# A change to a kernel

A Trainium2 kernel in Tile. Each change is traced through the code before it is run; then its result is given, and at the end why.

## The inputs

From the reference program:

~~~python
kernel_name = 'mk_cond_resid_d1_seqx_r2_c37050'
_drawn_inputs = setup_inputs
def setup_inputs(seed: int=0):
    np.random.seed(seed)
    _w = jnp.asarray
    def _rec_inputs():
        import jax
        import jax.numpy as jnp
        _rk = jax.random.key(seed)
        x = 7.22e-05 + 1 * jax.random.normal(jax.random.fold_in(_rk, 1), (8, 512, 1024), jnp.float32)
        _lenS = 512 - jax.random.randint(jax.random.fold_in(_rk, 7), (8,), 0, max(1, 512 // 4) + 1, jnp.int32)
        _lenS2 = 512 - jax.random.randint(jax.random.fold_in(_rk, 8), (8,), 0, max(1, 512 // 4) + 1, jnp.int32)
        cond_2048 = jax.random.bernoulli(jax.random.fold_in(_rk, 11), 0.5063, (8, 1024)).astype(jnp.float32)
        return (x, cond_2048)
    x, cond_2048 = _rec_inputs()
    def _L0_cond_setup():
        import jax, jax.numpy as jnp
        import numpy as np
        NH = 8
        NEG = -1e+30
        key = jax.random.key(seed)
        k1, k2, k3, k4 = jax.random.split(key, 4)
        B, D, T = (4, 512, 1024)
        x = jax.random.normal(k1, (B, D, T), dtype=jnp.float32)
        mask = jax.random.randint(k2, (B, T), 0, 2).astype(jnp.float32)
        lim = float(np.sqrt(6.0 / (D + D)))
        Wq = jax.random.uniform(k3, (D, D), dtype=jnp.float32, minval=-lim, maxval=lim)
        Wo = jax.random.uniform(k4, (D, D), dtype=jnp.float32, minval=-lim, maxval=lim)
        return {'x': x, 'mask': mask, 'Wq': Wq, 'Wo': Wo}
    _L0_cond_all = _L0_cond_setup()
    _L0_cond_in = {k: v for k, v in _L0_cond_all.items() if k in ('Wq', 'Wo')}
    del _L0_cond_all
    return {'x': x, 'cond_2048': cond_2048, 'L0_cond_Wq': _L0_cond_in['Wq'], 'L0_cond_Wo': _L0_cond_in['Wo']}
def setup_inputs(seed=0):
    import zlib
    import numpy as np
    out = dict(_drawn_inputs(seed))
    spreads = {}
    factors = {}
    for name, (base, spread) in spreads.items():
        noise = np.random.default_rng([zlib.crc32(name.encode()), seed]).standard_normal(out[name].shape)
        drawn = base * np.exp(spread * noise) if base else spread * noise
        out[name] = jnp.asarray(drawn.astype(out[name].dtype))
    for name, factor in factors.items():
        out[name] = (out[name] * factor).astype(out[name].dtype)
    return out
~~~

## The kernel

This version passes the check below. Parts that the changes do not touch are left out, as marked.

~~~python
import math
from collections import defaultdict, deque
from contextlib import ExitStack
import concourse.bass as bass
import concourse.tile as tile
from concourse import mybir
from concourse.masks import make_identity
from concourse._compat import with_exitstack
F32 = mybir.dt.float32
I32 = mybir.dt.int32
AF = mybir.ActivationFunctionType
ALU = mybir.AluOpType
AX = mybir.AxisListType
PSUM = bass.MemoryType.PSUM
DRAM = bass.MemoryType.DRAM
NH = 8
NEG = -1e30
BIG = 3.0e38
Q = 32
SHORT = 536
LONG = 576
TINY = 1e-26
@with_exitstack
def attention_of_all_tokens(ctx, tc, x, mask, out, ident, wqT, woT):
    nc = tc.nc
    B, D, T = x.shape
    P = 128
    DK = D // NH
    SCALE = 1.0 / math.sqrt(DK)
    ND = D // P
    NT = T // P
    NB = 512
    NN = T // NB
    G = NB // P
    A = P // Q
    sb = ctx.enter_context(tc.tile_pool(name="gsb", bufs=2))
    ps = ctx.enter_context(tc.tile_pool(name="gps", bufs=2, space=PSUM))
    dr = ctx.enter_context(tc.tile_pool(name="gdr", bufs=2, space=DRAM))
    def bank(name):
        return ps.tile([P, NB], F32, tag="t", name=name, bufs=4)
    xs, cqs, ncs, npens = {}, {}, {}, {}
    def load_batch(b):
        xs[b] = []
        for c in range(ND):
            xt = sb.tile([P, T], F32, tag="x", name=f"x_{b}_{c}", bufs=ND)
            nc.sync.dma_start(xt, x[b, c * P : (c + 1) * P, :])
            xs[b].append(xt)
    def load_mask(b):
        cq = sb.tile([P, NT], F32, tag="cq", name=f"cq_{b}")
        with nc.allow_non_contiguous_dma(reason="a column of the mask"):
            nc.sync.dma_start(cq, mask[b].rearrange("(t p) -> p t", p=P))
        n = sb.tile([P, NB], F32, tag="nc", name=f"nc_{b}")
# ... lines 53 to 58 left out
        npen = sb.tile([P, T], F32, tag="npen", name=f"npen_{b}")
# ... lines 60 to 63 left out
    def prep_tasks(b, pr):
        nm = f"{b}_{pr}"
        qT = sb.tile([P, T], F32, tag="qT", name=f"qT_{nm}", bufs=1)
        def project(n):
# ... lines 68 to 80 left out
            for h in range(2):
                rows = slice(h * DK, (h + 1) * DK)
                q2 = sb.tile([P, T], F32, tag="q2", name=f"q2_{nm}_{h}", bufs=3)
# ... lines 84 to 86 left out
                k2 = sb.tile([P, NB], F32, tag="k2", name=f"k2_{nm}_{h}", bufs=3)
                nc.gpsimd.tensor_tensor(k2, q2[:, 0:NB], ncs[b], ALU.mult)
                q2s[b, pr, h], k2s[b, pr, h] = q2, k2
        def values():
            v = sb.tile([P, T], F32, tag="v", name=f"v_{nm}", bufs=1)
            nc.vector.transpose(
                v.rearrange("p (j b) -> p b j", j=Q), qT.rearrange("p (b j) -> p b j", j=Q)
            )
            vds[b, pr] = dr.tile([P, T], F32, tag="vd", name=f"vd_{nm}", bufs=3)
            nc.sync.dma_start(vds[b, pr], v)
        return [lambda n=n: project(n) for n in range(NN)] + [values]
    vds = {}
    def spread(b, pr, h):
        if (b, pr) not in vds:
            return
        v4 = sb.tile([P, DK, T // Q], F32, tag="v4", name=f"v4_{b}_{pr}_{h}", bufs=2)
        for a in range(A):
            nc.sync.dma_start(
                v4[a * Q : (a + 1) * Q, :, :].rearrange("i (d j) b -> i d (j b)", d=2),
                vds[b, pr][h * DK : (h + 1) * DK, :].rearrange("(d i) n -> i d n", i=Q),
            )
        v4s[b, pr, h] = v4
    es, rs, sums, ris, tes, rbs, cTs, avs = {}, {}, {}, {}, {}, {}, {}, {}
    def scores(u):
        b, pr, h, c = u
        nm = "%d_%d_%d_%d" % u
        q2, k2 = q2s[b, pr, h], k2s[b, pr, h]
        s = ps.tile([P, T], F32, tag="s", name=f"s_{nm}")
# ... lines 115 to 123 left out
        if c == 0:
            sums[b, pr, h] = sb.tile([P, NT], F32, tag="sum", name=f"sum_{nm}")
            rs[b, pr, h] = sb.tile([P, T // Q, NT, Q], F32, tag="r", name=f"r_{nm}")
        e = sb.tile([P, T], F32, tag="e", name=f"e_{nm}", bufs=3)
        least = sb.tile([P, 1], F32, tag="least", name=f"least_{nm}", bufs=4)
        nc.vector.tensor_tensor_reduce(
            e, s, npens[b], cqs[b][:, c : c + 1], BIG, ALU.add, ALU.min, least
        )
        nc.scalar.activation(
# ... lines 133 to 135 left out
    def turn(u):
        b, pr, h, c = u
        nc.vector.transpose(
            rs[b, pr, h][:, :, c, :], es.pop(u).rearrange("p (b j) -> p b j", j=Q)
        )
    def invert(head):
        ris[head] = sb.tile([P, NT], F32, tag="ri", name="ri_%d_%d_%d" % head)
        nc.vector.reciprocal(ris[head], sums.pop(head))
    def shares(head):
        b, pr, h = head
# ... lines 146 to 149 left out
        rt = sb.tile([NT, P], F32, tag="rt", name=f"rt_{nm}")
        nc.scalar.copy(rt, pt[:NT, :P])
        row = dr.tile([NT, P], F32, tag="row", name=f"row_{nm}")
        nc.sync.dma_start(row, rt)
        if h == 0:
            rbs[b, pr] = sb.tile([P, T], F32, tag="rb", name=f"rb_{nm}", bufs=1)
# ... lines 156 to 159 left out
    def attend(head, part):
        b, pr, h = head
# ... lines 162 to 166 left out
        for g in range(part * A // 2, (part + 1) * A // 2):
            for t in range(NT):
                m = t % 2
                for a in range(A):
                    nc.tensor.matmul(
                        av[a][m * DK : (m + 1) * DK, 0 : NT * Q],
                        v4[a * Q : (a + 1) * Q, :, A * t + g],
                        r[a * Q : (a + 1) * Q, A * t + g, :, :].rearrange("p c j -> p (c j)"),
                        start=(g == 0 and t < 2),
                        stop=(g == A - 1 and t >= NT - 2),
                    )
        if part == 0:
            return
        rows = slice(h * DK, (h + 1) * DK)
        if h == 0:
            tes[b, pr] = [
                sb.tile([P, NT, A, Q], F32, tag=f"te{m}", name=f"te{m}_{nm}", bufs=1)
                for m in range(2)
            ]
            cTs[b, pr] = [
                sb.tile([P, NB], F32, tag="cT", name=f"cT_{nm}_{n}", bufs=10) for n in range(NN)
# ... lines 188 to 197 left out
        for n in range(NN):
# ... lines 199 to 204 left out
            )
        if h == 1 and pr == ND - 1:
            outs.extend(lambda ec=ec, n=n: output(b, ec, n) for n in range(NN) for ec in range(ND))
    def output(b, ec, n):
        nm = f"{b}_{ec}_{n}"
        cols = slice(n * NB, (n + 1) * NB)
        xr = sb.tile([P, NB], F32, tag="xr", name=f"xr_{nm}")
# ... lines 212 to 221 left out
        o = sb.tile([P, NB], F32, tag="o", name=f"o_{nm}")
# ... lines 223 to 228 left out
    with tc.manual_schedule():
# ... lines 230 to 236 left out
        for i in range(len(heads) + 1):
            head = heads[i] if i < len(heads) else None
            before = heads[i - 1] if i else None
            if head:
                b, pr, h = head
                if h == 0:
                    nxt = order.index((b, pr)) + 1
                    if nxt < len(order):
                        preps.extend(prep_tasks(*order[nxt]))
                elif pr == ND - 2 and b + 1 < B:
                    load_batch(b + 1)
                    load_mask(b + 1)
            for s in range(NT // 2):
                for c in (2 * s, 2 * s + 1):
                    if head:
                        scores((*head, c))
                    if last:
                        turn(last)
                        if last[3] == NT - 1:
                            invert(last[:3])
                    last = (*head, c) if head else None
                if s in (1, 2) and before:
                    attend(before, s - 1)
                    if s == 2 and order.index(before[:2]) + 1 < len(order):
                        spread(*order[order.index(before[:2]) + 1], before[2])
                if s in (0, 3):
                    if preps:
                        preps.popleft()()
                    if outs and not (head and head[2] == 0):
                        outs.popleft()()
                if s == 0 and before:
                    shares(before)
        while outs:
            outs.popleft()()
def attention_of_kept_tokens(ctx, tc, x, mask, wq, wo, out, ident, wqT, woT, verdict, flag):
    nc = tc.nc
    B, D, T = x.shape
    P = 128
    DK = D // NH
    SCALE = 1.0 / math.sqrt(DK)
    ND = D // P
    NT = T // P
    NB = 512
    NN = T // NB
    G = NB // P
    A = P // Q
    NQ = 4
    NC = -(-LONG // P)
    LAST = NC - 1
    LP = LAST * P
    W = NC * P
    assert LP < SHORT < LONG == LP + DK and DK == P // 2
    NK = KH = END = 0
    sizes, places = [], []
    heads = [slice(h * DK, (h + 1) * DK) for h in range(2)]
    def fit_to(n):
        nonlocal NK, KH, END
        NK, KH, END = n, n // 2, n - LP
        assert max(Q, END) in (Q, DK)
        sizes[:] = [P] * LAST + [END]
        places[:] = [slice(END + c * P, END + (c + 1) * P) for c in range(LAST)] + [slice(0, END)]
    sb = ctx.enter_context(tc.tile_pool(name="fsb", bufs=2))
    ps = ctx.enter_context(tc.tile_pool(name="fps", bufs=2, space=PSUM))
    dr = ctx.enter_context(tc.tile_pool(name="fdr", bufs=2, space=DRAM))
    keep = ctx.enter_context(tc.tile_pool(name="keep", bufs=1))
    quadrant = keep.tile([P, A], F32, name="quadrant")
    within = keep.tile([P, Q], F32, name="within")
    key = keep.tile([P, NC], F32, name="key")
    kept = keep.tile([P, B], F32, name="kept")
    origin = keep.tile([P, B, NT], I32, name="origin")
    placed = keep.tile([P, B, NT], F32, name="placed")
    block_origin = keep.tile([P, NT], I32, name="block_origin")
    pads = keep.tile([P, B, NC], F32, name="pads")
    pens = keep.tile([P, B, NC], F32, name="pens")
    blanks = keep.tile([P, B, NC], F32, name="blanks")
    low = keep.tile([P, 2, LAST], F32, name="low")
    lowest = keep.tile([P, DK], F32, name="lowest")
    sums = [keep.tile([P, 2, NC], F32, name=f"sums_{i}") for i in range(2)]
    ris = [keep.tile([P, Q], F32, name=f"ris_{i}") for i in range(2)]
    homes = [keep.tile([B * NT, P], F32, name=f"home_{i}") for i in range(2)]
    seen = {}
    ranks = dr.tile([B * NT, P], F32, name="ranks", bufs=1)
    rows_of_x = [dr.tile([T + 1, D], F32, name=f"xd_{b}", bufs=1) for b in range(B)]
    def bank(name, tag="t"):
        return ps.tile([P, NB], F32, tag=tag, name=name, bufs=2)
    weights = {}
    xs, xbars, xmeans, xins, xcs, searches = {}, {}, {}, {}, {}, {}
    stores = [[], []]
    def load_piece(b, r, d, queue=None):
        if r == 0 and d == 0:
            xs[b] = []
        if d == 0:
            xs[b].append(sb.tile([P, ND, NB], F32, tag="x", name=f"x_{b}_{r}", bufs=NN))
        rows = x[b, d * P : (d + 1) * P, r * NB : (r + 1) * NB]
        (queue or nc.sync).dma_start(xs[b][r][:, d, :], rows)
    def turn_first(i):
        n = T // NQ
        if i == 0:
            seen["xt"] = sb.tile([P, D // Q, T // A], F32, tag="whole", name="xt_0", bufs=1)
        xt = seen["xt"].rearrange("p k n -> p (k n)").rearrange("p (k c) -> p k c", c=P)
        xt = xt[:, i * n // Q : (i + 1) * n // Q, :]
        r, at = divmod(i * n, NB)
        nc.vector.transpose(
            xt.rearrange("p k (d f) -> p k d f", d=ND),
            xs[0][r][:, :, at : at + n].rearrange("p d (k t) -> p k d t", t=Q),
        )
        for a in range(A):
            rows = rows_of_x[0][:T, a * P : (a + 1) * P]
            to = rows.rearrange("(a k t) c -> a t k c", a=A, t=Q)[i]
            (nc.sync, nc.gpsimd)[a % 2].dma_start(to, xt[a * Q : (a + 1) * Q, :, :])
    def turn(b, i):
        n = T // NQ
        r, at = divmod(i * n, NB)
        xt = sb.tile([P, n // Q, P], F32, tag="xt", name=f"xt_{b}_{i}", bufs=2)
        nc.vector.transpose(
            xt.rearrange("p k (d f) -> p k d f", d=ND),
            xs[b][r][:, :, at : at + n].rearrange("p d (k t) -> p k d t", t=Q),
        )
        def store():
            for a in range(A):
                rows = rows_of_x[b][:T, a * P : (a + 1) * P]
                if b < B - 1:
                    to = rows.rearrange("(k a t) c -> a t k c", a=A, t=Q)[i]
                else:
                    to = rows.rearrange("(a k t) c -> a t k c", a=A, t=Q)[i]
                nc.sync.dma_start(to, xt[a * Q : (a + 1) * Q, :, :])
        stores[1].append(store)
    def end_rows(b, queue=None):
        (queue or nc.gpsimd).dma_start(
            rows_of_x[b][T, :].rearrange("(a f) -> a f", a=Q), seen["zero"]
        )
    def add_features(b, i):
        r, d = divmod(i, ND)
        if i == 0:
            xbars[b] = (sb if b else keep).tile([P, ND, NN], F32, tag=f"xbar_{min(b, 1)}", name=f"xbar_{b}")
        junk = sb.tile([P, NB], F32, tag="junka", name=f"junka_{b}_{i}", bufs=1)
        nc.scalar.activation(junk, xs[b][r][:, d, :], AF.Copy, accum_out=xbars[b][:, d, r : r + 1])
    def mean_of(b):
        total = sb.tile([P, ND], F32, tag="total", name=f"total_{b}")
        nc.vector.tensor_tensor(total, xbars[b][:, :, 0], xbars[b][:, :, 1], ALU.add)
        xmeans[b] = sb.tile([P, ND, A], F32, tag="mean", name=f"mean_{b}")
        nc.vector.tensor_tensor(
            xmeans[b],
            total.unsqueeze(2).to_broadcast([P, ND, A]),
            quadrant.unsqueeze(1).to_broadcast([P, ND, A]),
            ALU.mult,
        )
    def place_ranks(b):
        rank = sb.tile([P, T], F32, tag="rank", name=f"rank_{b}", bufs=1)
        found = sb.tile([P, NC], F32, tag="found", name=f"found_{b}")
        if b:
            source = sb.tile([P, NC], I32, tag="source", name=f"source_{b}")
        else:
            source = keep.tile([P, NC], I32, name="source_0")
        searches[b] = rank, found, source
    def load_ranks(b, queue=None):
        place_ranks(b)
        (queue or nc.sync).dma_start(
            searches[b][0],
            ranks[b * NT : (b + 1) * NT, :].rearrange("c p -> (c p)").partition_broadcast(P),
        )
    def search(b, i):
        rank, found, source = searches[b]
        junk = sb.tile([P, T], F32, tag="junk", name=f"junk_{b}_{i}", bufs=1)
        col = slice(i, i + 1)
        n = T - i * P
        nc.vector.tensor_scalar(
            junk[:, :n], rank[:, i * P :], key[:, col], 0.0, ALU.is_le, ALU.add, accum_out=found[:, col]
        )
        nc.vector.tensor_scalar(source[:, col], found[:, col], float(i * P), None, ALU.add)
    def wait_for_values(pair):
        tick = sb.tile([1, 2], F32, tag="tick", name="tick_%d_%d" % pair)
        nc.gpsimd.tensor_copy(tick, vs[pair][0:1, 0, DK - 1 : DK + 1])
    def gather(b, i):
        n = sizes[i]
        if i == 0:
            xins[b] = []
        xin = sb.tile([P, D], F32, tag="xin", name=f"xin_{b}_{i}", bufs=NC)
        nc.gpsimd.indirect_dma_start(
            out=xin[:n, :],
            out_offset=None,
            in_=rows_of_x[b],
            in_offset=bass.IndirectOffsetOnAxis(ap=searches[b][2][:n, i : i + 1], axis=0),
        )
        xins[b].append(xin)
    def collect(b, i, tag="t", copy=None):
        n = sizes[i]
        xin = xins[b][i]
        pt = bank(f"xc_{b}_{i}", tag)
        for d in range(ND):
            nc.tensor.transpose(
                pt[:, d * n : (d + 1) * n], xin[:n, d * P : (d + 1) * P], ident[:n, :n]
            )
        (copy or nc.vector.tensor_copy)(
            xcs[b][:, :, i * P : i * P + n],
            pt[:, : ND * n].rearrange("p (d n) -> p d n", d=ND),
        )
    def put_mean(b):
        xcs[b] = sb.tile([P, ND, NK + 1], F32, tag="xc", name=f"xc_{b}", bufs=2)
        pm = bank(f"mean_{b}")
        for d in range(ND):
            nc.tensor.matmul(
                pm[d * Q : (d + 1) * Q, :A], within, xmeans[b][:, d, :], start=True, stop=True
            )
        nc.vector.tensor_scalar(xcs[b][:, :, NK], pm[:, :A], 1.0 / T, None, ALU.mult)
    qTs, qms, vs, tops, biases, shares = {}, {}, {}, {}, {}, {}
    pqs = {}
    def place_queries(pair, tag="t"):
        b, pr = pair
        span = max(Q, END)
        n = NK + -(-(W - NK) // span) * span
        qTs[pair] = sb.tile([P, n], F32, tag="qT", name=f"qT_{b}_{pr}", bufs=2)
        pqs[pair] = [bank(f"pq_{b}_{pr}_{hf}", tag) for hf in range(2)]
    def project_first(pair):
        b, pr = pair
        place_queries(pair)
        for hf in range(2):
            n = KH + hf
            for d in range(ND):
                nc.tensor.matmul(
                    pqs[pair][hf][:, :n],
                    wqT[:, d, pr * P : (pr + 1) * P],
                    xcs[b][:, d, hf * KH : hf * KH + n],
                    start=(d == 0),
                    stop=(d == ND - 1),
                )
        take_queries(pair)
    def project(pair, cross, tag="t"):
        b, pr = pair
        if not cross:
            place_queries(pair, tag)
        for d in range(ND):
            for r in range(2):
                rows = slice(r * DK, (r + 1) * DK)
                hf = r ^ cross
                n = KH + hf
                for h in range(2):
                    at = pr * P + h * DK
                    mm = nc.tensor.matmul(
                        pqs[pair][hf][heads[h], :n],
                        wqT[rows, d, at : at + DK],
                        xcs[b][rows, d, hf * KH : hf * KH + n],
                        start=(not cross and d == 0),
                        stop=(cross == 1 and d == ND - 1),
                    )
                    if cross:
                        pass_gate(mm)
        if cross:
            take_queries(pair)
    def take_queries(pair):
        b, pr = pair
        qT = qTs[pair]
        lo, hi = pqs.pop(pair)
        note(nc.scalar.copy(qT[:, :KH], lo[:, :KH]))
        nc.vector.tensor_copy(qT[:, KH:NK], hi[:, :KH])
        span = max(Q, END)
        again = qT[:, NK:].rearrange("p (r k) -> p r k", k=span)
        nc.vector.tensor_copy(
            again, hi[:, KH - span : KH].unsqueeze(1).to_broadcast([P, again.shape[1], span])
        )
        qms[pair] = sb.tile([P, 1], F32, tag="qm", name=f"qm_{b}_{pr}", bufs=4)
        nc.vector.tensor_copy(qms[pair], hi[:, KH : KH + 1])
    def turn_values(pair):
        nm = "%d_%d" % pair
        qT = qTs[pair]
        v = vs[pair] = sb.tile([P, NC, P], F32, tag="v", name=f"v_{nm}", bufs=2)
# ... lines 503 to 521 left out
    def square(pair):
        sq = sb.tile([P, NC, P], F32, tag="sq", name="sq_%d_%d" % pair, bufs=1)
        nc.scalar.activation(sq, vs[pair], AF.Square)
        return sq
    def top_of(pair, sq):
        nm = "%d_%d" % pair
        lengths = sb.tile([P, 2 * NC], F32, tag="len", name=f"len_{nm}")
        nc.vector.tensor_reduce(
            lengths,
            sq.rearrange("p c (h d) -> p (c h) d", h=2),
            axis=AX.X,
            op=ALU.add,
        )
        tops[pair] = sb.tile([P, 1], F32, tag="top", name=f"top_{nm}")
        nc.vector.tensor_reduce(tops[pair], lengths, axis=AX.X, op=ALU.max)
    def bias_of(pair):
        b, pr = pair
# ... lines 539 to 551 left out
        m = sb.tile([P, 3], F32, tag="m", name=f"m_{nm}")
# ... lines 553 to 556 left out
        biases[pair] = sb.tile([P, NC], F32, tag="bias", name=f"bias_{nm}")
        nc.vector.tensor_scalar(biases[pair], pens[:, b, :], m, None, ALU.add)
    def blank_share(pair):
        b, pr = pair
        nm = f"{b}_{pr}"
        share = sb.tile([P, NC], F32, tag="share", name=f"share_{nm}")
        nc.scalar.activation(share, biases[pair], AF.Exp)
        nc.vector.tensor_tensor(share, share, blanks[:, b, :], ALU.mult)
        nc.vector.tensor_tensor(share, pads[:, b, :], share, ALU.subtract)
        shares[pair] = share
# ... lines 567 to 570 left out
    def note(read):
        reader[0] = reader[0] or read.ins.name
    def open_slot():
        gate[0] = reader[0] or reader[1]
        reader[0] = None
    def pass_gate(mm):
        if gate[0]:
            tc.add_manual_dep(mm.ins, gate[0], behind, reason="other row tiles' banks")
            gate[0] = None
    def scores(pair, c):
        qT, nm = qTs[pair], "%d_%d_%d" % (*pair, c)
        acc = sums[pair[1] % 2]
        if c < LAST:
            e = sb.tile([P, 2, 2, KH], F32, tag="e", name=f"e_{nm}", bufs=4)
            s = [ps.tile([P, 2, NB], F32, tag="s", name=f"s_{nm}_{h}") for h in range(2)]
# ... lines 586 to 598 left out
        else:
            e = sb.tile([P, 2, KH], F32, tag="el", name=f"el_{nm}")
            s = ps.tile([P, 2, NB], F32, tag="s", name=f"s_{nm}")
# ... lines 602 to 624 left out
    def weigh(pair, c, cross):
        v, e = vs[pair], es[pair, c]
        first = (pair, c) not in begun
        begun.add((pair, c))
        if c == 0 and first:
            avs[pair] = [bank("av_%d_%d_%d" % (*pair, hf), "av") for hf in range(2)]
        for r in range(2):
            rows = slice(r * DK, (r + 1) * DK)
            hf = r ^ cross
            for h in range(2):
                mm = nc.tensor.matmul(
                    avs[pair][hf][heads[h], :KH],
                    v[rows, c, heads[h]],
                    e[rows, h, hf, :] if c < LAST else e[rows, h, :],
                    start=(c == 0 and first),
                    stop=(c == LAST),
                )
                pass_gate(mm)
    def weigh_behind(pair, before, c):
        cross = c in (2, 4)
        if c == 0:
            if before:
                weigh(before, LAST - 1, cross)
                weigh(before, LAST, cross)
            return
        if c > 1:
            weigh(pair, c - 2, cross)
        weigh(pair, c - 1, cross)
    def place_contexts(pair):
        b, pr = pair
        half = (b, pr // 2)
        if pr % 2 == 0:
            n = LP + max(Q, END)
            halves[half] = sb.tile([P, 2, n], F32, tag="cT", name="cT_%d_%d" % half, bufs=ND)
        cTs[pair] = halves[half][:, pr % 2, :]
        return cTs[pair]
    def end_values(pair):
        cT = place_contexts(pair)
        for hf, av in enumerate(avs.pop(pair)):
            read = nc.scalar.copy(cT[:, hf * KH : (hf + 1) * KH], av[:, :KH])
        note(read)
    def end_values_last(pair):
        cT = place_contexts(pair)
        for hf, av in enumerate(avs.pop(pair)):
            if hf:
                sum_last(pair)
            cols = slice(hf * KH, (hf + 1) * KH)
            nc.vector.tensor_tensor(cT[:, cols], av[:, :KH], rbs[pair][:, cols], ALU.mult)
        mean_last(pair)
    def mean_last(pair):
        cT = cTs[pair]
        n = cT.shape[1] - NK + 1
        nc.vector.tensor_copy(cT[:, NK - 1 :], qms.pop(pair).to_broadcast([P, n]))
    def spread(pair, inv):
        rb = rbs[pair] = sb.tile([P, W], F32, tag="rb", name="rb_%d_%d" % pair)
        for at, n in ((0, LAST), (LAST, 1)):
# ... lines 681 to 691 left out
    def inverses(pair):
        b, pr = pair
        acc, ri = sums[pr % 2], ris[pr % 2]
        nc.vector.tensor_tensor(
            acc, acc, shares.pop(pair).unsqueeze(1).to_broadcast([P, 2, NC]), ALU.add
        )
        nc.vector.tensor_tensor(low, low, acc[:, :, :LAST], ALU.min)
        nc.vector.tensor_scalar(acc[:, :, :LAST], acc[:, :, :LAST], TINY, None, ALU.max)
        inv = ri[:, : 2 * NC].rearrange("p (h c) -> p h c", h=2)
        nc.vector.reciprocal(inv[:, :, :LAST], acc[:, :, :LAST])
        nc.vector.tensor_copy(inv[:, :, LAST], acc[:, :, LAST])
        return inv
    def invert(pair):
        b, pr = pair
        inverses(pair)
        ri = ris[pr % 2]
        rt = sb.tile([P, Q], F32, tag="rt", name=f"rt_{b}_{pr}")
        nc.vector.transpose(rt, ri)
        row = dr.tile([2, NC, A, Q], F32, tag="row", name=f"row_{b}_{pr}")
        for a in range(A):
            nc.gpsimd.dma_start(
                row[:, :, a, :].rearrange("h c j -> (h c) j"), rt[a * Q : a * Q + 2 * NC, :]
            )
        inverted[pair] = row
    def load_inverses(pair):
        b, pr = pair
        row = inverted.pop(pair)
        rb = sb.tile([P, W], F32, tag="rb", name=f"rb_{b}_{pr}")
        for h in range(2):
            nc.sync.dma_start(
                rb[h * DK : (h + 1) * DK, :],
                row[h].rearrange("c a j -> (c a j)").partition_broadcast(DK),
            )
        rbs[pair] = rb
    def sum_last(pair):
        rb = rbs[pair]
        end = rb[:, LP : LP + DK]
        nc.vector.tensor_tensor(end, end, rb[:, LP + DK : W], ALU.add)
        nc.vector.tensor_tensor(lowest, lowest, end, ALU.min)
        nc.vector.tensor_scalar(end, end, TINY, None, ALU.max)
        nc.vector.reciprocal(end, end)
    def contexts(pair):
        sum_last(pair)
        cT, rb = cTs[pair], rbs.pop(pair)
        nc.vector.tensor_tensor(cT[:, :NK], cT[:, :NK], rb[:, :NK], ALU.mult)
        mean_last(pair)
    ods, gs, wholes, pos, inverted = {}, {}, {}, {}, {}
    def place_outputs(b):
        if b not in ods:
            ods[b] = dr.tile([NK, D], F32, tag="od", name=f"od_{b}")
        return ods[b]
    def output(b, i, k=0, of=1):
# ... lines 744 to 746 left out
        if k == 0:
            pos[b, i] = sb.tile([P, D], F32, tag="oc", name=f"oc_{b}_{i}", bufs=ND)
# ... lines 749 to 751 left out
        for pr in range(ND):
# ... lines 753 to 766 left out
    def mix_weights(k):
        m = 2 * P
        at = lambda i, j: woT[:, 2 * i : 2 * i + 2, j * m : (j + 1) * m]
        mix = [weights["mix"][:, d, :].rearrange("p (k e) -> p k e", k=2) for d in range(ND)]
        a, c = ((at(0, 1), at(0, 0)), (at(1, 1), mix[0]), (at(1, 1), at(0, 1)), (at(1, 0), mix[1]))[k]
        nc.vector.tensor_tensor(mix[k], a, c, ALU.subtract)
    def quarter(b, i, j):
        return halves[b, j][:, :, i * 2 * P : (i + 1) * 2 * P]
    def mix_contexts(b, k):
        if k == 3:
            mixes[b, 3] = mixes[b, 1]
        else:
            mixes[b, k] = sb.tile([P, 2, 2 * P], F32, tag="mix", name=f"mix_{b}_{k}")
        op = ALU.add if k == 0 else ALU.subtract
        a, c = (
            lambda: (quarter(b, 1, 0), quarter(b, 1, 1)),
# ... lines 783 to 787 left out
    def half_product(b, k):
        m = 2 * P
        mix = [weights["mix"][:, d, :].rearrange("p (k e) -> p k e", k=2) for d in range(ND)]
        at = lambda i, j: woT[:, 2 * i : 2 * i + 2, j * m : (j + 1) * m]
# ... lines 792 to 811 left out
        if k == 1:
            sides[b, 1] = sb.tile([P, D], F32, tag="oc", name=f"side_{b}_1", bufs=ND)
# ... lines 814 to 817 left out
        if k in (5, 6):
            sides[b, k] = sb.tile([P, D], F32, tag="oc", name=f"side_{b}_{k}", bufs=ND)
# ... lines 820 to 822 left out
        if (b, row) not in joined:
            joined[b, row] = sb.tile([P, 2, D], F32, tag="joined", name=f"joined_{b}_{row}")
        to = joined[b, row]
        def join(col, other):
            cols = slice(col * m, (col + 1) * m)
            note(nc.vector.tensor_tensor(to[:, :, cols], po, side(other), ALU.add))
        if k in (2, 3):
            join(k - 2, 1 if k == 2 else 5)
        if k == 7:
            join(1, 5)
        if row and (b, 8) in sides:
            join(0, 6)
        elif row:
            nc.vector.tensor_tensor(side(6), po, side(6), ALU.add)
        whole = k == 3 or row and (b, 8) in sides
        sides[b, 8] = sides.get((b, 8)) or bool(row) or None
        if sides[b, 8] is None:
# ... lines 840 to 847 left out
    def plain(pr):
        return woT[:, pr, :].rearrange("p (a d f) -> p d a f", a=A, d=ND)
    def last_products(b, i, prs, po):
        n = max(Q, sizes[i])
        for pr in prs:
# ... lines 853 to 868 left out
    def width(i):
        return D * max(Q, sizes[i]) // P
    def begin_output(b, i):
        po = bank(f"pa_{b}_{i}")
        last_products(b, i, range(ND - 1), po)
        pa = sb.tile([P, D], F32, tag="xin", name=f"pa_{b}_{i}", bufs=NC)
        note(nc.scalar.copy(pa[:, : width(i)], po[:, : width(i)]))
        partials[i] = pa
    def end_output(b, i, tag):
# ... lines 878 to 880 left out
        last_products(b, i, [ND - 1], po)
        tag = "oc" if i < LAST else "short"
        oc = sb.tile([P, w], F32, tag=tag, name=f"oc_{b}_{i}", bufs=ND if i < LAST else 1)
        nc.vector.tensor_tensor(oc[:, :w], po[:, :w], partials[i][:, :w], ALU.add)
# ... lines 885 to 891 left out
    def place_blocks():
        for a in range(A):
            for j in range(A):
                nc.gpsimd.tensor_copy(
                    block_origin[a * Q : (a + 1) * Q, j::A],
                    placed[j * Q : (j + 1) * Q, 0, a * (NT // A) : (a + 1) * (NT // A)],
                )
    def in_blocks(t):
        return t.rearrange("(k f) (a n) -> a f k n", f=Q, a=A)
    def load_rows(b, i):
        g = sb.tile([P, D], F32, tag="g", name=f"g_{b}_{i}", bufs=NT)
        if b:
            nc.sync.dma_start(g, rows_of_x[b][i * P : (i + 1) * P, :])
        else:
            rows = rows_of_x[b][:T, :].rearrange("(a n) c -> a n c", a=A)
            for a in range(A):
                nc.sync.dma_start(g[a * Q : (a + 1) * Q, :], rows[a, i * Q : (i + 1) * Q, :])
        gs[b, i] = g
    def finish_blocks(b, i):
        if i == 0:
            wholes[b] = sb.tile([P, D // Q, T // A], F32, tag="whole", name=f"whole_{b}", bufs=1)
# ... lines 913 to 916 left out
        )
        n = NT if b + 3 < B else G
        if (i + 1) % n == 0:
            cols = slice((i + 1 - n) * Q, (i + 1) * Q)
            def store(a):
                nc.sync.dma_start(
                    in_blocks(out[b])[a][:, :, cols], whole[a * Q : (a + 1) * Q, :, cols]
                )
            stores[0].extend(lambda a=a: store(a) for a in range(A))
    def fetch_last(b):
        for i in range(NT):
            tag, bufs = ("xin", NC) if i < NC else ("g", NT)
            g = sb.tile([P, D], F32, tag=tag, name=f"g_{b}_{i}", bufs=bufs)
            rows = min(NK, END + (i + 1) * P)
            nc.gpsimd.indirect_dma_start(
                out=g,
                out_offset=None,
                in_=ods[b][0:rows, :],
                in_offset=bass.IndirectOffsetOnAxis(ap=origin[:, b, i : i + 1], axis=0),
            )
            gs[b, i] = g
    def fetch(b, i):
        nc.gpsimd.indirect_dma_start(
            out=gs[b, i],
            out_offset=None,
            in_=ods[b],
            in_offset=bass.IndirectOffsetOnAxis(
                ap=origin[:, b, i : i + 1] if b else block_origin[:, i : i + 1], axis=0
            ),
            compute_op=ALU.add,
        )
    def finish_tokens(b, i):
        r, at = divmod(i * P, NB)
        xr = xs[b][r][:, :, at : at + P]
        pt = bank(f"o_{b}_{i}", ("t", "av")[i % 2])
        for d in range(ND):
            cols = slice(d * P, (d + 1) * P)
            nc.tensor.transpose(pt[:, cols], gs[b, i][:, cols], ident)
        nc.vector.tensor_tensor(xr, pt.rearrange("p (d t) -> p d t", d=ND), xr, ALU.add)
        nc.scalar.dma_start(
            out[b, :, i * P : (i + 1) * P].rearrange("(d p) t -> p d t", d=ND), xr
        )
    def issue_stores(n=1):
        for store in stores[1]:
            store()
        stores[1] = stores[0][:n]
        stores[0] = stores[0][n:]
    pairs = [(b, pr) for b in range(B) for pr in range(ND)]
    def load_weights(w, nm, queue=None):
        ws = []
        for e in range(ND):
            t = sb.tile([P, D], F32, tag="g", name=f"{nm}_{e}", bufs=NT)
            (queue or nc.sync).dma_start(t, w[e * P : (e + 1) * P, :])
            ws.append(t)
        return ws
    def load_outputs():
        t = weights["mix"] = weights.get("mix") or keep.tile([P, ND, D], F32, name="wo")
        for e in range(ND):
            nc.sync.dma_start(t[:, e, :], wo[e * P : (e + 1) * P, :])
        return [t[:, e, :] for e in range(ND)]
# ... lines 977 to 989 left out
    def turn_outputs(d, tag):
        pt = bank(f"wo_t{d}", tag)
        for e in range(ND):
            nc.tensor.transpose(
                pt[:, e * P : (e + 1) * P], weights["wo"][e][:, d * P : (d + 1) * P], ident
            )
        nc.scalar.copy(
            woT[:, d, :].rearrange("p (a d f) -> p a d f", a=A, d=ND),
            pt.rearrange("p (d a f) -> p a d f", a=A, d=ND),
        )
    def early():
        BC = B * NT
        mrow = keep.tile([BC, P], F32, name="mrow")
# ... lines 1003 to 1007 left out
        seen["zero"] = keep.tile([Q, D // Q], F32, name="zero")
# ... lines 1009 to 1011 left out
        ones = keep.tile([P, P], F32, name="ones")
        nc.gpsimd.memset(ones, 1.0)
        upto = keep.tile([P, P], F32, name="upto")
        before = keep.tile([BC, B, NT], F32, name="before")
        same = keep.tile([BC, B], F32, name="same")
        def where(t, src, pattern, op, base, mult):
            nc.gpsimd.affine_select(
                t, src, pattern=pattern, compare_op=op, fill=0.0, base=base, channel_multiplier=mult
            )
# ... lines 1021 to 1036 left out
        totals = keep.tile([BC, 2], F32, name="totals")
        spread = keep.tile([BC, 2, P], F32, name="spread")
        odd = keep.tile([BC, P], F32, name="odd")
# ... lines 1040 to 1046 left out
        mcol = keep.tile([P, BC], F32, name="mcol")
        nc.scalar.copy(mcol, pt[:, :BC])
        pr = bank("rank_t")
# ... lines 1050 to 1056 left out
        rank = keep.tile([BC, P], F32, name="rank_row")
        nc.scalar.copy(rank, pr[:BC, :P])
        nc.vector.tensor_copy(kept, pk[:, 0:B])
        most = keep.tile([P, 2], F32, name="most")
# ... lines 1061 to 1076 left out
        nc.vector.tensor_tensor(most[:, 0:1], most[:, 0:1], most[:, 1:2], ALU.add)
        nc.vector.tensor_scalar(verdict, most[:, 0:1], float(2 * T), None, ALU.min)
        nc.vector.memset(low, 1.0)
        nc.vector.memset(lowest, 1.0)
# ... lines 1081 to 1086 left out
        for i in range(NC):
            search(0, i)
        for i in range(ND):
            turn_keys(i, ("av", "t")[i % 2])
# ... lines 1091 to 1094 left out
    def load_mixed():
        BC = B * NT
        mids = slice(NT, (B - 1) * NT)
        by_rows = mask.rearrange("b (c p) -> b c p", p=P)
        by_blocks = mask[1 : B - 1].rearrange("b (a c q) -> a b c q", a=A, q=Q)
        mixed = seen["mixed"] = keep.tile([BC, P], F32, tag="mixed", name="mixed")
        nc.sync.dma_start(mixed[:NT, :], by_rows[0])
        nc.sync.dma_start(mixed[(B - 1) * NT :, :], by_rows[B - 1])
        for a in range(A):
            nc.sync.dma_start(mixed[mids, a * Q : (a + 1) * Q], by_blocks[a])
    def turn_mixed():
        BC = B * NT
        mixed, totals, spread, mcol = (seen[k] for k in ("mixed", "totals", "spread", "mcol"))
        pt = bank("mixed_t")
        nc.tensor.transpose(pt[:, :BC], mixed, ident[:BC, :BC])
        nc.scalar.copy(mcol, pt[:, :BC])
        nc.vector.tensor_reduce(totals[:, 0:1], mixed, axis=AX.X, op=ALU.add)
        nc.vector.tensor_copy(spread[:, 0, :], totals[:, 0:1].to_broadcast([BC, P]))
    def rank_mixed():
        BC = B * NT
        pr = bank("rank_mixed_t")
        nc.tensor.matmul(pr[:BC, :P], seen["mcol"], seen["upto"], start=True, stop=False)
        nc.tensor.matmul(
            pr[:BC, :P],
            seen["before"].rearrange("p b c -> p (b c)"),
            seen["spread"][:, 0, :],
            start=False,
            stop=True,
        )
        rank = seen["rank"] = keep.tile([BC, P], F32, tag="mixed_rank", name="mixed_rank")
        note(nc.scalar.copy(rank, pr[:BC, :P]))
        nc.sync.dma_start(ranks, rank)
    def count_blanks():
        for c in range(LAST):
            nc.vector.tensor_scalar(blanks[:, :, c], kept, -1.0, float(NK), ALU.mult, ALU.add)
        nc.vector.tensor_scalar(
            blanks[:DK, :, LAST], kept[:DK, :], -1.0, float(KH), ALU.mult, ALU.add
        )
        nc.vector.tensor_scalar(blanks[:DK, :, LAST], blanks[:DK, :, LAST], 0.0, None, ALU.max)
        nc.vector.tensor_scalar(
            blanks[DK:P, :, LAST], kept[DK:P, :], -1.0, float(NK), ALU.mult, ALU.add
        )
        nc.vector.tensor_scalar(
            blanks[DK:P, :, LAST], blanks[DK:P, :, LAST], float(KH), None, ALU.min
        )
    def place_all():
        BC = B * NT
        mrow, rank = seen["mixed"], seen["rank"]
        home, wrap = homes
        nc.vector.tensor_scalar(home, rank, float(-NK), None, ALU.add)
        nc.vector.tensor_tensor(home, home, mrow, ALU.mult)
        nc.vector.tensor_scalar(home, home, float(NK - 1 + END), None, ALU.add)
        nc.vector.tensor_scalar(wrap, home, float(NK), float(-NK), ALU.is_ge, ALU.mult)
        nc.vector.tensor_tensor(home, home, wrap, ALU.add)
    def turn_places():
        BC = B * NT
        pt = bank("home_t")
        nc.tensor.transpose(pt[:, :BC], homes[0], ident[:BC, :BC])
        nc.vector.tensor_copy(placed, pt[:, :BC].rearrange("p (b c) -> p b c", c=NT))
        nc.vector.tensor_copy(origin, placed)
    def plan():
        todo = defaultdict(list)
        held = {}
        def put(b, pr, c, task, *args, rank=0):
            todo[b, pr, c].append((rank, task, args))
        def squares(pair):
            held[pair] = square(pair)
        def bias_and_share(pair):
            bias_of(pair)
            blank_share(pair)
        for p, (b, pr) in enumerate(pairs[:-1]):
            ahead = pairs[p + 1]
            if p:
                put(b, pr, 1, project, ahead, 1, rank=5)
            put(b, pr, 2, turn_values, ahead, rank=5)
            put(b, pr, 3, squares, ahead, rank=0)
            put(b, pr, 4, lambda pair: top_of(pair, held.pop(pair)), ahead, rank=0)
            put(b, pr, 4, bias_and_share, ahead, rank=4)
        for n in range(1, B):
            if n == 1:
                turns = [(0, 0, 0), (0, 0, 1), (0, 0, 3), (0, 0, 4)]
                finds = [(0, 1, 0), (0, 1, 3), (0, 1, 3), (0, 1, 4), (0, 2, 0)]
                feats = [None] * (ND + 2) + [(0, 0, 4), (0, 1, 0)]
                takes = finds
                means, mean = (0, 2, 1), (0, 2, 3)
                turned = [(0, 2, 3)] * NC
            else:
                b = n - 2
                if n == 2:
                    loads = [(0, 1, i) for i in range(NC)] + [(0, 2, i) for i in range(3)]
                    turns = [(0, 2, 3), (0, 2, 4), (0, 3, 1), (0, 3, 3)]
                    feats = [(0, 2, 3)] * 2 + [(0, 2, 4)] * 2
                    feats += [(0, 3, 0), (0, 3, 1), (0, 3, 2), (0, 3, 4)]
                else:
                    loads = [(b, 0, i) for i in range(4)]
                    loads += [(b, 1, 0), (b, 1, 2), (b, 1, 4), (b, 2, 0)]
                    turns = [(b, 1, 1), (b, 2, 1), (b, 2, 3), (b, 3, 1)]
                    feats = [(b, 1, 1), (b, 1, 4), (b, 2, 1), (b, 2, 4), (b, 2, 4)]
                    feats += [(b, 3, 1), (b, 3, 4), (b, 3, 4)]
                for i in range(NN * A):
                    put(*loads[i], load_piece, n, i // A, i % A)
                put(b, 2, 0, load_ranks, n)
                finds = [(b + 1, 0, min(i, 3)) for i in range(NC)]
                takes = [(b + 1, 0, 0)] + [(b + 1, 0, 3)] * (NC - 1)
                put(b + 1, 0, 3, wait_for_values, (b + 1, 1), rank=1)
                means, mean = (b + 1, 0, 1), (b + 1, 0, 3)
                turned = [(b + 1, 1, 3)] * 2 + [(b + 1, 2, 3)] * 2 + [(b + 1, 1, 3)]
            for i in range(NQ):
                put(*turns[i], turn, n, i, rank=6.8 if turns[i][2] == LAST - 1 else 1)
            for i in range(NN * ND):
                if feats[i]:
                    put(*feats[i], add_features, n, i, rank=1)
            for i in range(NC):
                put(*finds[i], search, n, i)
                put(*takes[i], gather, n, i, rank=2)
                if i in (0, 2):
                    put(*turned[i], collect, n, i, rank=7)
                else:
                    put(*turned[i], collect, n, i, "t", nc.scalar.copy, rank=7.2)
            put(*means, mean_of, n)
            put(*mean, put_mean, n, rank=6.5)
        for b in range(B - 1):
            nxt = b + 1
            steps = ((1, 2), (6, 5), (7, 4, LAST + P), (3,))
            at = [(nxt, 1), (nxt, 2), (nxt, 3), (nxt + 1, 0)]
            if b == B - 3:
                steps = ((1, 2), (6, 5, LAST + P), (7, 3, 4))
            elif b == B - 2:
                steps = ((1, 2, 6, 5, 4, 7, 3, LAST + P),)
            for i, step in enumerate(steps):
                for k in step:
                    task, k = (output, k - P) if k > P else (half_product, k)
                    put(*at[i], 3, task, b, k, rank=7.1)
                    if b == B - 2 and task is half_product and k == 5:
                        for j in (2, 3):
                            put(*at[i], 3, mix_contexts, b, j, rank=7.1)
            if b < B - 2:
                put(nxt, 1, 3, mix_contexts, b, 0, rank=6.8)
                put(nxt, 1, 3, mix_contexts, b, 1, rank=6.8)
                put(nxt, 3, 2, mix_contexts, b, 2, rank=5.5)
                put(nxt, 3, 2, mix_contexts, b, 3, rank=5.5)
            else:
                for k in range(2):
                    put(nxt, 1, 1 + k, mix_contexts, b, k, rank=5.5)
            if b < B - 3:
                after = [(nxt + 1, i // NC, i % NC) for i in range(4 * NC)]
                firsts, slots = after[3:], after[6:]
                ends = [(2, 0), (2, 3), (2, 3), (2, 4), (3, 0), (3, 3), (3, 3), (3, 3)]
                ends = [(nxt + 1, *at) for at in ends]
            elif b == B - 3:
                firsts = [(nxt, 2 + i // NC, i % NC) for i in range(2, 2 + NT)]
                slots = [(nxt + 1, 0, i // 2) for i in range(NT)]
                ends = [(1, 0), (1, 0)] + [(1, 3)] * (NT - 2)
                ends = [(nxt + 1, *at) for at in ends]
            else:
                firsts = [(nxt, 1 + i // NC, i % NC) for i in range(NT)]
                slots = [(2, 1), (2, 1), (2, 2), (2, 3), (2, 4), (3, 0), (3, 0), (3, 1)]
                slots = [(nxt, *at) for at in slots]
                ends = [(nxt, 3, c) for c in (0, 0, 3, 3, 3, 3, 3, 3)]
            for i in range(NT):
                put(*firsts[i], load_rows, b, i, rank=1)
                put(*slots[i], fetch, b, i, rank=3)
            for i, at in enumerate(ends):
                put(*at, finish_blocks, b, i, rank=(2, 2, 2, 6.8, 4.5)[at[2]])
        last = B - 1
        for i in (LAST, 0, 1, 2):
            put(last, 3, 3 + (i == 2), begin_output, last, i, rank=7)
        for k in range(ND):
            put(*((0, 3, 1), (0, 3, 2), (0, 3, 3), (1, 1, 2))[k], mix_weights, k, rank=5.5)
        put(0, 0, 1, turn_mixed, rank=7)
        put(0, 0, 3, rank_mixed, rank=3)
        put(0, 0, 4, load_ranks, 1)
        put(0, 1, 1, place_all, rank=1)
        put(0, 1, 3, turn_places, rank=7)
        for b in range(2, B):
            put(0, 3, b % NC, end_rows, b, rank=2)
        put(0, 2, 2, place_blocks, rank=0)
        return todo
    def late(n):
        fit_to(n)
        ods.clear()
        begun.clear()
        sides.clear()
        joined.clear()
        reader[:] = None, None
        mean_of(0)
        for i in range(NC):
            gather(0, i)
        count_blanks()
        end_rows(1)
        for r in range(NN):
            for d in range(ND):
                load_piece(1, r, d, nc.gpsimd)
        load_mixed()
        put_mean(0)
        if n != SHORT:
            load_outputs()
        turn_outputs(0, "av")
        for i in range(NC):
            if i < ND - 1:
                turn_outputs(i + 1, "av")
            collect(0, i, "t", nc.scalar.copy if i == LAST else None)
        project_first(pairs[0])
        for i in range(ND):
            add_features(1, i)
        turn_values(pairs[0])
        sq = square(pairs[0])
        for i in range(ND, ND + 2):
            add_features(1, i)
        project(pairs[1], 0, "av")
        open_slot()
        top_of(pairs[0], sq)
        bias_of(pairs[0])
        blank_share(pairs[0])
        todo = plan()
        settled = defaultdict(list)
        for p in range(len(pairs) - 2):
            settled[p + 1, LAST].append(pairs[p])
        inv = None
        for p, pair in enumerate(pairs):
            b, pr = pair
            before = pairs[p - 1] if p else None
            final = p + 1 == len(pairs)
            for c in range(NC):
                scores(pair, c)
                open_slot()
                if c == 0 and not final:
                    project(pairs[p + 1], int(p == 0))
                weigh_behind(pair, before, c)
                if c == 0 and before:
                    end_values(before)
                    if final:
                        inv = inverses(before)
                    else:
                        invert(before)
                tasks = sorted(todo[b, pr, c], key=lambda t: t[0])
                for rank, task, args in tasks:
                    if rank < 5:
                        task(*args)
                if final and c == 1:
                    spread(before, inv)
                    contexts(before)
# ... lines 1337 to 1341 left out
                issue_stores(1 + (p >= len(pairs) - ND - 1))
                if before in inverted and c == 2:
                    load_inverses(before)
        while stores[0] or stores[1]:
# ... lines 1346 to 1354 left out
        worst = sb.tile([P, 2], F32, tag="worst", name="worst")
        nc.vector.tensor_reduce(
            worst[:, 0:1], low.rearrange("p h c -> p (h c)"), axis=AX.X, op=ALU.min
        )
        nc.vector.tensor_reduce(worst[:, 1:2], lowest, axis=AX.X, op=ALU.min)
        nc.vector.tensor_tensor(worst[:, 0:1], worst[:, 0:1], worst[:, 1:2], ALU.min)
        pt = bank("worst_t")
        nc.tensor.transpose(pt[:1, :P], worst[:, 0:1], ident)
        one = sb.tile([1, 1], F32, tag="one", name="one")
        nc.vector.tensor_reduce(one, pt[:1, :P], axis=AX.X, op=ALU.min)
        nc.vector.tensor_scalar(one, one, TINY, None, ALU.is_lt)
        nc.vector.tensor_copy(flag, one)
# ... lines 1367 to 1371 left out
def turn_all_weights(ctx, tc, weights, ident):
    nc = tc.nc
    P, ND, D = weights[0][1].shape
    sb = ctx.enter_context(tc.tile_pool(name="wsb", bufs=2 * ND))
    ps = ctx.enter_context(tc.tile_pool(name="wps", bufs=2, space=PSUM))
    for k, (w, wT) in enumerate(weights):
        rows = []
        for e in range(ND):
            t = sb.tile([P, D], F32, tag="w", name=f"w_{k}_{e}")
            nc.sync.dma_start(t, w[e * P : (e + 1) * P, :])
            rows.append(t)
        for d in range(ND):
            pt = ps.tile([P, D], F32, tag="wt", name=f"wt_{k}_{d}")
# ... lines 1385 to 1398 left out
):
    nc = tc.nc
    B, D, T = x.shape
    P = 128
    ND = D // P
    const = ctx.enter_context(tc.tile_pool(name="const", bufs=1))
    ident = const.tile([P, P], F32, name="ident")
    wqT = const.tile([P, ND, D], F32, name="wqT")
    woT = const.tile([P, ND, D], F32, name="woT")
    verdict = const.tile([P, 1], I32, name="verdict")
    flag = const.tile([1, 1], I32, name="flag")
# ... lines 1410 to 1427 left out
_INS = ['x', 'cond_2048', 'L0_cond_Wq', 'L0_cond_Wo']
_OUTS = [((8, 512, 1024), 'float32')]
def kernel(**inputs):
# ... lines 1431 to 1437 left out
    for name in _INS:
        a = _np.ascontiguousarray(inputs[name])
        arrays[f"in_{name}_dram"] = a
        args.append(nc.dram_tensor(f"in_{name}_dram", a.shape, _mybir.dt.from_np(a.dtype), kind="ExternalInput").ap())
    for i, (shape, dtype) in enumerate(_OUTS):
        dt = _mybir.dt.from_np(_np.dtype(dtype))
        args.append(nc.dram_tensor(f"out_{i}_dram", shape, dt, kind="ExternalOutput").ap())
# ... lines 1445 to 1450 left out
~~~

## The check

Each version is built for the chip and then run in the instruction-level simulator with its race detector on. The run must end, and the outputs must be finite and agree with the reference within bounds. A version can fail by a data race, a semaphore race, a deadlock, NaN or inf, wrong values, a read of memory that it has not written, or a refusal by the build. The simulator fills memory that was never written with NaN and refuses most reads of bytes that still belong to an earlier tile. Tile gives a tile its slot at its first write; tiles of one tag take their slots in the order in which the code first writes them, while other ready work may be reordered; a deadlock over slots is found when the kernel is built.

## Change 1, to the kernel above

~~~diff
--- before.py
+++ after.py
@@ -410,7 +410,7 @@
     def gather(b, i):
         n = sizes[i]
         if i == 0:
-            xins[b] = []
+            xins[b] = {}
         xin = sb.tile([P, D], F32, tag="xin", name=f"xin_{b}_{i}", bufs=NC)
         nc.gpsimd.indirect_dma_start(
             out=xin[:n, :],
@@ -418,7 +418,7 @@
             in_=rows_of_x[b],
             in_offset=bass.IndirectOffsetOnAxis(ap=searches[b][2][:n, i : i + 1], axis=0),
         )
-        xins[b].append(xin)
+        xins[b][i] = xin
     def collect(b, i, tag="t", copy=None):
         n = sizes[i]
         xin = xins[b][i]
@@ -1194,9 +1194,10 @@
                 for i in range(NN * A):
                     put(*loads[i], load_piece, n, i // A, i % A)
                 put(b, 2, 0, load_ranks, n)
-                finds = [(b + 1, 0, min(i, 3)) for i in range(NC)]
-                takes = [(b + 1, 0, 0)] + [(b + 1, 0, 3)] * (NC - 1)
-                put(b + 1, 0, 3, wait_for_values, (b + 1, 1), rank=1)
+                finds = [(b + 1, 0, c) for c in (0, 1, 3, 4, 2)]
+                takes = [(b + 1, 0, 0), (b + 1, 0, 1), (b + 1, 0, 3), (b + 1, 1, 0), (b + 1, 0, 3)]
+                for pr in range(ND - 1):
+                    put(b + 1, pr, 3, wait_for_values, (b + 1, pr + 1), rank=1)
                 means, mean = (b + 1, 0, 1), (b + 1, 0, 3)
                 turned = [(b + 1, 1, 3)] * 2 + [(b + 1, 2, 3)] * 2 + [(b + 1, 1, 3)]
             for i in range(NQ):
@@ -1205,7 +1206,7 @@
                 if feats[i]:
                     put(*feats[i], add_features, n, i, rank=1)
             for i in range(NC):
-                put(*finds[i], search, n, i)
+                put(*finds[i], search, n, i, rank=4.6 if finds[i][2] == LAST else 0)
                 put(*takes[i], gather, n, i, rank=2)
                 if i in (0, 2):
                     put(*turned[i], collect, n, i, rank=7)
@@ -1238,7 +1239,9 @@
                     put(nxt, 1, 1 + k, mix_contexts, b, k, rank=5.5)
             if b < B - 3:
                 after = [(nxt + 1, i // NC, i % NC) for i in range(4 * NC)]
-                firsts, slots = after[3:], after[6:]
+                firsts = after[3:]
+                slots = [(1, 3)] * 3 + [(2, 0)] + [(2, 3)] * 3 + [(3, 0)]
+                slots = [(nxt + 1, *at) for at in slots]
                 ends = [(2, 0), (2, 3), (2, 3), (2, 4), (3, 0), (3, 3), (3, 3), (3, 3)]
                 ends = [(nxt + 1, *at) for at in ends]
             elif b == B - 3:
~~~

### Trace

1. Hunks in order.
 - `gather`: `xins[b]` becomes a dict keyed by `i`; the tiles are tag `xin`, bufs NC.
 - `plan`, n >= 2: new `finds` and `takes` lists, and `wait_for_values` three times per batch. This touches `source`, `found`, `junk`, `xin` and `tick`.
 - `plan`, every n: `search` gets rank 4.6 when its slot's third number is LAST, and rank 0 otherwise.
 - `plan`, b < B - 3: `slots` for `fetch` becomes an explicit list of eight. It touches the `g` tiles, `ods` and `origin`/`block_origin`.

2. The constants are D = 512, ND = 4, T = 1024, NT = 8, B = 8. NC = -(-576 // 128) = 5, LAST = 4 and LP = 512.

3. Dict against list. `collect` reads `xins[b][i]`, which works for a dict with that key. With `xins[b].append` the out-of-order gather would have placed tile 4 at index 3, so the dict is what the new order needs. `gather(b, 0)` resets it first, and i = 0 sits in the earliest slot of every list. `late` calls `gather(0, i)` for i = 0..4 in order. No printed line iterates over `xins`. This one closes.

4. n >= 2, taking n = 2 so that b = 0 and b + 1 = 1. The searches are 0 at (1,0,0), 1 at (1,0,1), 2 at (1,0,3), 3 at (1,0,4) and 4 at (1,0,2). The gathers are 0 at (1,0,0), 1 at (1,0,1), 2 at (1,0,3), 4 at (1,0,3) and 3 at (1,1,0). Does each search come before its gather?
 - Gathers 0, 1 and 2 share a slot with their search, at rank 0 against rank 2, so the search comes first.
 - Gather 4 at c = 3 follows search 4 at c = 2.
 - Gather 3 at (1,1,0) follows search 3 at (1,0,4), whose rank is 4.6.
 
 The sort is `sorted(todo[b, pr, c], key=lambda t: t[0])`, and 4.6 < 5 puts that search in the printed first loop. For n = 7 the batch is 6, with the same shape. Column by column, the order holds for n >= 2.

5. Slots of `xin`: five, first written in the order 0, 1, 2, 4, 3. Collects 0, 1 and 4 come at (b+1,1,3), and 2 and 3 at (b+1,2,3). The next batch's gather 0 is at (b+2,0,0), after all of them. The `source` tag has two slots, and the next `load_ranks` is at (b+1,2,0), after gather 3. No slot cycle appears.

6. `wait_for_values` now runs at (b+1, pr, 3) for pr = 0, 1, 2, on pair (b+1, pr+1). It reads `vs[pair][0:1, 0, DK - 1 : DK + 1]`. `vs[pair]` is set by `turn_values` at (b+1, pr, 2), rank 5, which is one slot earlier. The body of `turn_values` is partly left out, but pr = 0 already reads the same elements of the same kind of tile. The operand is SBUF, so it is legal on GpSimd. `tick` has 2 slots, and nothing holds a tick tile after the copy. It closes.

7. n == 1 keeps its own lists: `finds = [(0, 1, 0), (0, 1, 3), (0, 1, 3), (0, 1, 4), (0, 2, 0)]` and `takes = finds`. The rank expression applies here too, since the loop `for i in range(NC): put(*finds[i], search, n, i, rank=4.6 if finds[i][2] == LAST else 0)` serves every n. What ranks result?
 - i = 0: third number 0, search rank 0, gather rank 2.
 - i = 1 and 2: third number 3, search rank 0, gather rank 2.
 - i = 3: `finds[3]` is (0,1,4) and 4 == LAST, so search rank 4.6. `put(*takes[3], gather, 1, 3, rank=2)` lands in the same slot (0,1,4) at rank 2.
 - i = 4: (0,2,0), search rank 0, gather rank 2.
 
 For i = 3 the sorted list therefore runs `gather(1, 3)` before `search(1, 3)`. Before the change the search had rank 0 and ran first.

8. Does anything else write column 3 of `source_1` earlier? `searches[1]` is made in `place_ranks(1)`, from `load_ranks` at (0,0,4), with `source = sb.tile([P, NC], I32, tag="source", ...)`. Printed writers are only `nc.vector.tensor_scalar(source[:, col], found[:, col], ...)` with `col = slice(i, i + 1)`. By the time gather 3 is traced, columns 0, 1 and 2 are written and column 3 is not. For b = 0 the tile is `source_0` in `keep`, so this is the first `source` tile of the pass and no older rank list sits beneath it under that tag.

9. Could the scheduling repair the order? Dependencies follow trace order. The gather traced first becomes a reader and the later search a write after read, so it waits for the gather. `in_offset=...ap=searches[b][2][:n, i : i + 1]` with n = `sizes[3]` = 128 reads all 128 partitions of column 3. Nothing orders the search ahead, and no semaphore can be missing or raced, because the order is fixed the wrong way round.

10. What do the offsets hold? They are memory that was never written (NaN fill), or bytes of another tile's past use of that space. NaN bits read as int32 are no row number of `rows_of_x[1]`, which has T + 1 = 1025 rows, so the address is out of bounds as well. Both end as a bad read at the indirect DMA, before any output of batch 1. This happens on every schedule, in either `late(n)`, since NC and LAST do not depend on n.

11. `fetch` for b < B - 3, taking b = 0, nxt + 1 = 2. `load_rows` comes at (2,0,3), (2,0,4), (2,1,0) to (2,1,4), (2,2,0). Fetches 0-2 come at (2,1,3), 3 at (2,2,0), 4-6 at (2,2,3), 7 at (2,3,0), each after its load. Finishes come at (2,2,0) for 0, (2,2,3) rank 6.8 for 1 and 2, (2,2,4) for 3, (2,3,0) for 4, and (2,3,3) for 5-7. Every finish follows its fetch. The last piece of `ods[0]` is at (2,0,3), earlier than (2,1,3). This hunk holds.

12. Weighing. The dict, the n >= 2 lists, the ticks and the fetch slots all hold in the printed lines. The shared rank expression reaches the n == 1 list, whose gather stays in the same slot at rank 2. `gather(1, 3)` is then expected to use an offset column that nothing has written. The forecast is a failure by a read of unwritten memory, or the out-of-bounds access it leads to.

Verdict before the run: it reads memory that it has not written, or goes out of bounds (chance of passing: 3 in 100).

### Result

The version read memory that it had not written, or went out of bounds.

~~~text
RuntimeError: Attempt to read data for sbuf tensor source_1_726 (id: 110) accessed memory that's uninitialized
~~~

## Trying a fix

Steps 7 to 9 found this fault. The message names `source_1_726`, the `source` tile of batch 1, whose column 3 `gather(1, 3)` reads at rank 2 in slot (0, 1, 4), ahead of `search(1, 3)` at rank 4.6. The late rank must be kept from n == 1.

~~~diff
--- before.py
+++ after.py
@@ -1207,5 +1207,5 @@
                     put(*feats[i], add_features, n, i, rank=1)
             for i in range(NC):
-                put(*finds[i], search, n, i, rank=4.6 if finds[i][2] == LAST else 0)
+                put(*finds[i], search, n, i, rank=4.6 if n > 1 and finds[i][2] == LAST else 0)
                 put(*takes[i], gather, n, i, rank=2)
                 if i in (0, 2):
~~~

With n == 1 every search is back at rank 0, ahead of its gather at rank 2 in the shared slot, so column 3 is written first. For n >= 2 the late search keeps rank 4.6 and its gather comes one slot later. The remaining risk lies in parts the first run may not have reached: the `xin` order 0, 1, 2, 4, 3, the added ticks and the moved fetches. Their slots of `xin`, `source` and `g` count out, so a pass is likely. Chance of passing: 90 in 100.

The patched version passed the check.

The pass confirms that the order for n == 1 was the fault; the patched version was not run on a chip. The patch cures it: only batch 1's late rank is given up, and no order is added. Moving `takes[3]` for n == 1 to `(0, 2, 0)`, still ahead of collect 3 at `(0, 2, 3)`, would be another place. The dict, ticks and fetch slots ran together, so none is proven alone.

## Why change 1 failed

Within a slot the rank decides program order, by the `sorted` call in `late`. Tile derives dependencies from the accesses in that order, so a write placed after a read only waits for it. Before the change every search had rank 0 and every gather rank 2, which protected shared slots.

A chip would be harmed too (not run): the indirect DMA would take leftover bytes as row numbers for 128 rows of batch 1, and the later search could not mend that.

The trace in hindsight. Step 7 decided it, by applying the shared rank expression to the separate n == 1 lists and sorting the slot. Step 8 confirmed that the column had no earlier writer; both hold. The message settles which of step 10's possibilities shows first: uninitialized data in the offset tile. The patched version keeps the dict, the new n > 1 lists, the three ticks and the new fetch slots, so its pass clears those together in the simulator. Step 6 rested partly on the left-out body of `turn_values`.

To carry over. When a rank or priority expression changes inside a loop shared by several schedules, evaluate it for every list that reaches it. In each slot that holds both a producer and its reader, check that the producer still sorts first.
